# A change to a kernel

A Trainium2 kernel in raw Bass. Each change is traced through the code before it is run; then its result is given, and at the end why.

## The inputs

From the reference program:

~~~python
kernel_name = 'mk_prb_d1_jaxref_r8_59ca1d'
~~~

The reference program's inputs, by name, type and shape:

~~~text
L0_attn_x: float32 [4, 1024, 128]
L0_attn_Wq: float32 [128, 128]
L0_attn_bq: float32 [128]
L0_attn_Wk: float32 [128, 32]
L0_attn_bk: float32 [32]
L0_attn_Wv: float32 [128, 32]
L0_attn_bv: float32 [32]
L0_attn_Wo: float32 [128, 128]
L0_attn_bo: float32 [128]
L0_attn_g1: float32 [128]
L0_attn_b1: float32 [128]
L0_attn_Wf1: float32 [128, 512]
L0_attn_bf1: float32 [512]
L0_attn_Wf2: float32 [512, 128]
L0_attn_bf2: float32 [128]
L0_attn_g2: float32 [128]
L0_attn_b2: float32 [128]
L0_ffn_wqkv: float32 [2, 128, 1536]
L0_ffn_q_scale: float32 [2, 64]
L0_ffn_k_scale: float32 [2, 64]
L0_ffn_wo: float32 [2, 512, 128]
L0_ffn_ln_g: float32 [2, 128]
L0_ffn_ln_b: float32 [2, 128]
L0_ffn_w1: float32 [2, 128, 682]
L0_ffn_b1: float32 [2, 682]
L0_ffn_w2: float32 [2, 341, 128]
L0_ffn_b2: float32 [2, 128]
~~~

## The kernel

This version passes the check below. Parts that the changes do not touch are left out, as marked.

~~~python
from contextlib import ExitStack
import concourse.bass as bass
from concourse import mybir
F32 = mybir.dt.float32
F32R = mybir.dt.float32r
BF16 = mybir.dt.bfloat16
I32 = mybir.dt.int32
ALU = mybir.AluOpType
ACT = mybir.ActivationFunctionType
AX_X = mybir.AxisListType.X
P = 128
BATCH, T, D = 4, 1024, 128
TILES = T // P
CH = 512
CHUNKS = T // CH
TPC = CH // P
LAYERS = 2
A_KV, A_GRP, A_HD, A_WIN, A_FF = 4, 4, 8, 32, 4
B_H, B_HD, B_WIN = 8, 64, 64
B_QK = 2 * B_H * B_HD // P
HID = 341
# ... lines 22 to 28 left out
WA_N = 544
(V_G1, V_B1, V_G2, V_B2, V_BO, V_BF2, V_BVR, V_BQ, V_BQR, V_BK, V_BKR, V_BF1, V_BLK) = (
    0, 1, 2, 3, 4, 5, 6, 7, 8, 9, 10, 11, 15)
V_L = 19
(VL_G, VL_B, VL_B2, VL_QS, VL_B1) = (0, 1, 2, 3, 5)
VL_N = 11
# ... lines 35 to 41 stand in the diff
STAGES += [("out", 2)]
USE0 = {}
_n = 0
for _name, _k in STAGES:
    USE0[_name] = _n
# ... lines 47 to 60 stand in the diff
    if k == 6:
        return USE0[f"last{l}"]
    return USE0[f"ffn{l}"] + (6 + k if k < 2 else 7 + k)
def program(nc, x, wa, wo, wf1, wf2, wvr, vec, wb, wob, w1, w2, tabs, ident, center, ones, sum_heads, cbf, out):
    ctx = ExitStack()
    with ctx:
        def sb(name, shape, dt=F32):
            return ctx.enter_context(nc.sbuf_tensor(name, shape, dt))
        def sem(name):
            return ctx.enter_context(nc.semaphore(name))
# ... lines 71 to 76 left out
        wb_s = sb("wb_s", [P, LAYERS, 1536])
# ... lines 78 to 86 left out
        inv_norm = sb("inv_norm", [P, CHUNKS, TPC, 4, 4])
# ... lines 88 to 94 left out
        seln = cbf_s[0:24, o:o + 512]
# ... lines 96 to 102 left out
        hT = hTz[:, A_WIN:]
# ... lines 104 to 107 left out
        qk = sb("qk", [P, B_QK, T])
        vB = sb("vB", [P, TILES, B_H * B_HD])
        vS = sb("vS", [P, TILES, B_H * B_HD])
# ... lines 111 to 123 left out
        pm = vS[:, TILES - 2:TILES, :]
        ss = vS[:, TILES - 2:TILES, :]
        rT = sb("rT", [24, 2, CH], BF16)
        a_rec = sb("a_rec", [P, A_KV, A_W])
        gel = pm
        stat = sb("stat", [P, TILES, 6])
        mv = sb("mv", [P, TILES, 2])
        nw = sb("nw", [P, 4, 64])
        rsp = sb("rsp", [P, 2, TPC, 24], BF16)
# ... lines 133 to 136 left out
        bank = ctx.enter_context(nc.psum_tensor("bank", [P, 8, 512], F32))
# ... lines 138 to 143 left out
        s_load = sem("weights_loaded")
        first_x = sem("first_x_loaded")
        setup_v = sem("setup_vector")
        setup_p = sem("setup_pool")
        setup_mm = sem("setup_products")
        setup_link = sem("setup_step")
# ... lines 150 to 156 stand in the diff
        win_rec = sem("window_sums_inverted")
        win_norm = [sem("window_probs_scaled_vector"), sem("window_probs_scaled_pool")]
        win_turned = sem("window_probs_turned")
        win_laid = [sem("turned_probs_copied_vector"), sem("turned_probs_copied_scalar")]
        win_heads = sem("window_heads_ready")
        tok_norm = sem("tokens_normed")
        mm_full = sem("product_ready")
        drained = [sem(f"bank{b}_drained") for b in range(RING)]
        raw_rdy = sem("raw_copied")
        prod_rdy = sem("rotary_products")
        sum_rdy = sem("rotated")
        ss_done = sem("squares_summed")
        sums_copied = sem("sums_of_squares_copied")
        side_full = sem("norms_spread_aside")
        side_free = sem("keys_scaled_aside")
        sums_turned = sem("sums_of_squares_turned")
# ... lines 173 to 175 left out
        rt_rdy = sem("norms_copied")
        shift_rdy = sem("shifted")
# ... lines 178 to 209 left out
        def cc(c):
            return slice(c * CH, (c + 1) * CH)
# ... lines 212 to 258 left out
        with nc.Block() as block:
            @block.sync
            def _(sp):
                sp.dma_start(xn_tok[:, :, :], tokens(x, 0)).then_inc(first_x, 16)
                for dst, src in ((wa_s[:, :], wa), (vec_s[:, :], vec), (wo_s[:, :, :], wo), (wf1_s[:, :], wf1),
                                 (wvr_s, wvr), (w1_s[:, :, :], w1)):
                    sp.dma_start(dst, src).then_inc(s_load, 16)
                sp.dma_start(tab_s[:, 4:6, :], tabs[:, 4:6, :]).then_inc(tab_a_in, 16)
                sp.dma_start(wb_s[:, :, :], wb).then_inc(late_in, 16)
                sp.dma_start(tab_s[:, 0:4, :], tabs[:, 0:4, :]).then_inc(tab_b_in, 16)
# ... lines 269 to 276 left out
            def _(pool):
                pool.memset(vS[0:64, 0, :], 0.0).then_inc(setup_p, 1)
# ... lines 279 to 294 left out
            def _(dve):
# ... lines 296 to 307 left out
                dve.tensor_scalar(wa_s[:, :], wa_s[:, :], vec_s[:, V_G1:V_G1 + 1], None, ALU.mult).then_inc(setup_v, 1)
                dve.tensor_scalar(wf1_s[:, :], wf1_s[:, :], vec_s[:, V_G2:V_G2 + 1], None,
                                  ALU.mult).then_inc(setup_v, 1)
                for l in range(LAYERS):
                    g = V_L + l * VL_N + VL_G
                    dve.tensor_scalar(w1_s[:, l, :], w1_s[:, l, :], vec_s[:, g:g + 1], None,
                                      ALU.mult).then_inc(setup_v, 1)
# ... lines 315 to 317 left out
        def pair(br, c, k):
            return c * 2 + k if br < 0 else 4 + br * 16 + c * 8 + k
        def taken(eng, i):
            eng.wait_ge(drained[i % RING], i // RING + 1)
        def use_wait(eng, i):
            if i >= RING:
                eng.wait_ge(drained[i % RING], i // RING)
# ... lines 325 to 332 stand in the diff
        def apart_at(c, j):
            return qZ[:, c * CH // A_WIN:(c + 1) * CH // A_WIN, j, :]
        def query_norm(t):
            return inv_norm[:, t // TPC, t % TPC, :, 2:4]
        def wide(ap):
            return ap.unsqueeze(2).to_broadcast([P, 4, P])
        with nc.Fori(0, BATCH) as b:
            with nc.Block() as block:
                out_b = tokens(out, b)
                @block.sync
                def _(sp):
                    sp.wait_ge(tok_norm, TILES)
                    sp.wait_ge(mm_full, 4)
                    sp.dma_start(xn_tok[:, :, :], tokens(x, b + 1)).then_inc(next_in, 16)
                    for jb in range(LAYERS * CHUNKS * B_QK):
                        l, slot = jb // (CHUNKS * B_QK), jb % 4
                        sp.wait_ge(raw_rdy, RAW0[l] + jb % (CHUNKS * B_QK) + 1)
                        if jb >= 4:
# ... lines 351 to 366 stand in the diff
                        sp.wait_ge(out_rdy, c + 1)
                        sp.dma_start(out_b[:, c * TPC:(c + 1) * TPC, :],
                                     x_tok[:, c * TPC:(c + 1) * TPC, :]).then_inc(out_done, 16)
                    sp.wait_ge(out_done, 16 * CHUNKS)
                @block.gpsimd
                def _(pool):
# ... lines 373 to 378 left out
                    for br in (-1, 0, 1):
                        for c in range(CHUNKS):
                            for k in range(2 if br < 0 else B_QK):
                                j = pair(br, c, k)
                                if br < 0:
                                    taken(pool, USE0["a_proj"] + c * 4 + 2 * k)
                                    taken(pool, USE0["a_proj"] + c * 4 + 2 * k + 1)
                                    dst = sq[:, c, :] if k else kD[:, cc(c)]
                                else:
                                    continue
                                pool.tensor_tensor(dst, pc[:, j % 2, :], ps_[:, j % 2, :],
                                                   ALU.add).then_inc(sum_rdy, 1)
                        for t in range(TILES if br >= 0 else 0):
                            n = on(br, t)
                            pool.wait_ge(win_rec, n + 1)
                            p = prob[:, t % 2, 1, :, :]
                            pool.tensor_tensor(p, p, wide(recb[:, t % 2, 1, :]), ALU.mult).then_inc(win_norm[1], 1)
                @block.tensor
                def _(pe):
                    def product(i, parts, signal=True):
                        use_wait(pe, i)
                        m = parts[0][0].shape[1]
                        n = parts[0][1].shape[1]
                        for q, (lhs, rhs) in enumerate(parts):
                            mm = pe.matmul(bank[0:m, i % RING, 0:n], lhs, rhs, start=(q == 0),
                                           stop=(q == len(parts) - 1))
                        mm.then_inc(mm_full, 1)
                    def group_scores(n, pieces):
                        if n == 0:
                            pe.wait_ge(sum_rdy, pair(-1, CHUNKS - 1, 0) + 1)
# ... lines 409 to 477 left out
                    def group_out():
# ... lines 479 to 481 left out
                        for j in range(A_GRP):
                            for w in range(4):
                                r = slice(32 * w, 32 * w + 32)
                                mm = pe.matmul(bank[:, (u + w) % RING, 0:TILES * A_WIN], wo_s[r, j, :],
                                               OT[r, :, j * A_WIN:(j + 1) * A_WIN], start=(j == 0),
                                               stop=(j == A_GRP - 1), skip_group_check=True)
                                if j == A_GRP - 1:
                                    mm.then_inc(mm_full, 1)
                    def window_scores(l, t):
                        if t >= 2:
                            pe.wait_ge(win_exp, 2 * on(l, t - 1))
# ... lines 493 to 504 stand in the diff
                                      skip_group_check=True)
                        for h in range(4):
                            for half in range(2):
                                q0 = t * P + 64 * half
                                w = min(q0, B_WIN) + 64
                                for g in range(2):
                                    r = slice(64 * g, 64 * g + 64)
                                    mm = pe.matmul(dst[64 * half:64 * half + 64, g, (h + 1) * P - w:(h + 1) * P],
                                                   qk[r, h, q0:q0 + 64], qk[r, 4 + h, q0 + 64 - w:q0 + 64],
                                                   start=False, stop=(h == 3), skip_group_check=True)
                        mm.then_inc(win_scored, 1)
                    def window_turn(l, t):
                        for g in range(2):
                            pe.wait_ge(win_norm[g], on(l, t) + 1)
# ... lines 519 to 525 stand in the diff
                            mm.then_inc(win_turned, 1)
                    def window_weigh(l, t):
# ... lines 528 to 534 stand in the diff
                            for half in range(2):
                                for g in range(2):
                                    v = (vB if half else vS)[:, t, (2 * h + g) * B_HD:(2 * h + g + 1) * B_HD]
                                    mm = pe.matmul(head_bank[1][64 * g:64 * g + 64,
                                                                    h * P + 64 * half:h * P + 64 * half + 64],
                                                   v, probT[:, t % 2, g, h, 64 * half:64 * half + 64],
                                                   start=True, stop=True, skip_group_check=True)
                        mm.then_inc(win_heads, 1)
                    def window_attention(l):
                        for t in range(TILES):
                            if 1 < t + 1 < TILES:
# ... lines 546 to 550 left out
                            if t == 6:
                                pe.wait_ge(on_rdy, on(l, TPC))
                                for f in range(4):
                                    mm = pe.matmul(early, wob_s[:, l, f, :], oT[:, f, cc(0)], start=(f == 0),
                                                   stop=(f == 3))
                                mm.then_inc(early_sum, 1)
                            if t == 7:
                                pe.wait_ge(shift_rdy, l * 4 + 3)
                                pe.matmul(early, center_s[:, :], hT[:, cc(0)], start=True, stop=True)\
                                  .then_inc(early_cen, 1)
                        window_weigh(l, TILES - 2)
                        window_turn(l, TILES - 1)
                        window_weigh(l, TILES - 1)
# ... lines 564 to 569 left out
                    def ln_mean(name):
                        for c in range(CHUNKS):
                            taken(pe, USE0[name] + c)
                            product(USE0[f"{name}_mean"] + c,
                                    [(ones_s[:, 0:P], (oT[:, 1, cc(c)] if name == "a_ln" else sq[:, c, :]))])
# ... lines 575 to 584 left out
                    for c in range(CHUNKS):
                        for w in range(2):
                            i = USE0["in"] + 2 * c + w
                            use_wait(pe, i)
                            if w:
                                pe.wait_ge(tok_norm, (c + 1) * TPC)
# ... lines 591 to 594 left out
                            mm.then_inc(mm_full, 1)
                    u = USE0["a_proj"]
                    for c in range(CHUNKS):
                        taken(pe, USE0["in"] + 2 * c + 1)
                        for k, (w0, w1_) in enumerate(((WA_K, WA_KR), (WA_Q, WA_QR))):
                            product(u + c * 4 + 2 * k, [(wa_s[:, w0:w0 + P], hT[:, cc(c)])])
                            product(u + c * 4 + 2 * k + 1, [(wa_s[:, w1_:w1_ + P], hT[:, cc(c)])])
                    for wp in range(T // (2 * A_WIN)):
                        for half in range(2):
                            at = (2 * wp + half) * A_WIN
                            mm = pe.matmul(head_bank[0][64 * half:64 * half + 64, wp * 32:(wp + 1) * 32],
                                           hTz[:, at:at + 2 * A_WIN], wa_s[:, WA_V:WA_V + 32], start=True, stop=True,
# ... lines 607 to 610 left out
                    layernorm("a_ln", lambda c: aT[:, cc(c)],
                              lambda c: [taken(pe, USE0["a_wo"] + w) for w in range(4)])
                    pe.wait_ge(late_in, 16 * 4)
                    for l in range(LAYERS):
                        def sum_squares(c, part):
                            for m in range(4):
                                k = 4 * part + m
                                taken(pe, qk_use(l, c, k))
                                mm = pe.matmul(bank[32 * m:32 * m + 32, 4 + c, :], sum_s[:, part, :], sq[:, m, :],
                                               start=(part == 0), stop=(part == 1), skip_group_check=True)
                            mm.then_inc(ss_done, 1)
                        def turn_sums(c):
                            pe.wait_ge(sums_copied, l * CHUNKS + c + 1)
                            for tt in range(TPC):
                                mm = pe.transpose(bank[:, 4 + c, tt * P:(tt + 1) * P],
                                                  ss[:, c, tt * P:(tt + 1) * P], ident_s[:, :])
                            mm.then_inc(sums_turned, 1)
                        def turn_norms(c):
                            pe.wait_ge(rsp_rdy, l * CHUNKS + c + 1)
                            for tt in range(TPC):
# ... lines 631 to 672 stand in the diff
                        a_hidden(l, 0)
                        pe.wait_ge(shift_rdy, l * 4 + 4)
                        product(USE0[f"ln{l}"], [(center_s[:, :], hT[:, cc(1)])])
                        a_hidden(l, 1)
                        taken(pe, USE0[f"ln{l}"])
                        product(USE0[f"ln{l}_mean"], [(ones_s[:, 0:P], sq[:, 1, :])])
                        a_output(l)
                        def mlp_hidden(c, tiles):
                            pe.wait_ge(hn_rdy, (l + 1) * CHUNKS + c + 1)
                            for f in tiles:
                                start, w = HID_T[f]
                                for part in range(2):
                                    at = part * HID + start
                                    product(ffn_use(l, c, 2 * f + part), [(w1_s[:, l, at:at + w], hT[:, cc(c)])])
                        def mlp_output(c):
                            for f in range(3):
                                taken(pe, ffn_use(l, c, 2 * f))
                            product(ffn_use(l, c, 6), [(w2_s[0:w, l, f, :], oT[0:w, f, cc(c)])
# ... lines 691 to 695 left out
                        if l == 0:
                            pe.wait_ge(shift_rdy, 5)
                            for k in range(3):
                                at = qk_tile(k) * P
                                product(qk_use(1, 0, k), [(wb_s[:, 1, at:at + P], hT[:, cc(0)])])
                        mlp_output(1)
                    for c in range(CHUNKS):
# ... lines 703 to 709 left out
                        mm.then_inc(mm_full, 1)
                @block.scalar
                def _(act):
                    def attention():
                        def probs(n):
                            act.wait_ge(a_less, n + 1)
                            act.activation(a_prob[:, n % 4, :], a_prob[:, n % 4, :], ACT.Exp,
                                           scale=A_HD ** -0.5).then_inc(a_exp, 1)
                        def lay(n):
# ... lines 719 to 721 left out
                            act.activation(a_probT[:, n % 4, :], turn_bank[n % 2], ACT.Copy).then_inc(a_laid, 1)
                        def rows(quarter):
                            act.wait_ge(a_heads, A_KV * (quarter + 1))
                            act.activation(H_sb[:, quarter % 2, :], head_bank[quarter % 2], ACT.Copy).then_inc(a_rows, 1)
                        def keep(quarter):
                            act.wait_ge(a_back, quarter + 1)
                            act.activation(OT[:, 2 * quarter:2 * quarter + 2, :],
                                           head_bank[quarter % 2][:, 0:2 * P].rearrange("p (t q) -> p t q", t=2),
                                           ACT.Copy).then_inc(a_kept, 1)
# ... lines 731 to 739 left out
                    def copy_norms(l, c):
                        act.wait_ge(rt_full, l * CHUNKS + c + 1)
                        act.activation(rT[:, c, :], bank[0:24, 6 + c, 0:256].bitcast(BF16), ACT.Copy).then_inc(rt_rdy, 1)
                    def window_probs(l, t):
# ... lines 744 to 746 left out
                        for h in range(4):
                            ins = act.activation(prob[:, t % 2, 0, h, :], s_bank[t % 2][:, 0, h * P:(h + 1) * P],
                                                 ACT.Exp, bias=negb[:, t % 2, 0, h:h + 1],
                                                 scale=query_norm(t)[:, h, 0:1],
                                                 accum_out=sumb[:, t % 2, 0, h:h + 1])
                        ins.then_inc(win_exp, 1)
                        for h in range(4):
                            ins = act.activation(prob[:, t % 2, 1, h, :], s_bank[t % 2][:, 1, h * P:(h + 1) * P],
                                                 ACT.Exp, bias=negb[:, t % 2, 1, h:h + 1],
                                                 scale=query_norm(t)[:, h, 1:2])
                        ins.then_inc(win_exp, 1)
                    def window_lay(l, t):
# ... lines 759 to 761 left out
                        act.activation(probT[:, t % 2, 1, :, :], turn_bank[1].rearrange("p (h q) -> p h q", h=4),
                                       ACT.Copy).then_inc(win_laid[1], 1)
                    def window_out(l, t):
                        act.wait_ge(win_heads, on(l, t) + 1)
                        act.activation(oT[:, :, t * P:(t + 1) * P],
                                       head_bank[1].rearrange("p (f q) -> p f q", f=4), ACT.Copy).then_inc(on_rdy, 1)
# ... lines 768 to 785 left out
                    def layernorm(name):
                        for c in range(CHUNKS):
                            i = USE0[name] + c
                            centred, square, _, _ = ln_buffers(name, c)
                            act.wait_ge(mm_full, i + 1)
                            act.activation(centred, bank[:, i % RING, :], ACT.Copy).then_inc(raw_rdy, 1)
                            act.activation(square, bank[:, i % RING, :], ACT.Square).then_inc(drained[i % RING], 1)
                    def ln_root(name):
                        u = USE0[f"{name}_mean"]
                        for c in range(CHUNKS):
                            act.wait_ge(mm_full, u + c + 1)
                            act.activation(ln_buffers(name, c)[2], bank[:, (u + c) % RING, :], ACT.Ln,
                                           bias=eps_s[:, 0:1]).then_inc(drained[(u + c) % RING], 1)
                        for c in range(CHUNKS):
                            taken(act, u + c)
                            _, _, log, root = ln_buffers(name, c)
                            act.activation(root, log, ACT.Exp, scale=-0.5).then_inc(rstd_rdy, 1)
                    def a_hidden(c, half):
                        for q in range(2):
                            i, f = USE0[f"a_hid{c}{half}"] + q, 2 * half + q
                            act.wait_ge(mm_full, i + 1)
                            act.activation(oT[:, f, cc(c)], bank[:, i % RING, :], ACT.Gelu,
                                           bias=bias[:, V_BF1 + f:V_BF1 + f + 1]).then_inc(drained[i % RING], 1)
                    for c in range(CHUNKS):
                        for w in range(2):
                            i = USE0["in"] + 2 * c + w
                            act.wait_ge(mm_full, i + 1)
                            act.activation(xc(c) if w == 0 else hT[:, cc(c)], bank[:, i % RING, :], ACT.Copy)\
                               .then_inc(drained[i % RING], 1)
                    def apart(c):
                        act.wait_ge(sum_rdy, pair(-1, c, 1) + 1)
                        for j in range(2):
                            ins = act.activation(apart_at(c, j), sq[:, c, :].rearrange("p (w q) -> p w q", q=A_WIN), ACT.Identity,
                                                 scale=vec_s[:, V_BLK + j:V_BLK + j + 1])
# ... lines 820 to 823 left out
                    for half in range(2):
                        r = slice(64 * half, 64 * half + 64)
                        act.activation(vbd[r, :, :, A_E * half:A_E * half + A_HD],
                                       head_bank[0][r, :].rearrange("p (w g d) -> p w g d", g=A_KV, d=A_HD),
                                       ACT.Copy).then_inc(a_vlaid, 1)
                    apart(1)
# ... lines 830 to 835 stand in the diff
                                jb = j - 4
                                act.wait_ge(mm_full, i + 1)
                                if jb >= 4:
                                    act.wait_ge(prod_rdy, jb - 3)
                                g = V_L + l * VL_N + VL_QS + qk_tile(k) // 4
                                act.activation(raw[:, jb % 4, :], bank[:, i % RING, :], ACT.Identity,
                                               scale=vec_s[:, g:g + 1]).then_inc(raw_rdy, 1)
                                if jb >= 4:
# ... lines 844 to 864 stand in the diff
                        act.wait_ge(mm_full, i + 1)
                        act.activation(sq[:, 3, :], bank[:, i % RING, :], ACT.Copy)
                        act.activation(sq[:, 1, :], bank[:, i % RING, :], ACT.Square).then_inc(drained[i % RING], 1)
                        a_hidden(l, 1)
                        i = USE0[f"ln{l}_mean"]
                        act.wait_ge(early_mean, l + 1)
                        act.activation(pc[:, 0, :], early, ACT.Ln, bias=eps_s[:, 0:1]).then_inc(early_log, 1)
                        act.wait_ge(mm_full, i + 1)
                        act.activation(pc[:, 1, :], bank[:, i % RING, :], ACT.Ln,
                                       bias=eps_s[:, 0:1]).then_inc(drained[i % RING], 1)
                        act.wait_ge(early_log, l + 1)
                        act.activation(ps_[:, 0, :], pc[:, 0, :], ACT.Exp, scale=-0.5).then_inc(rstd_rdy, 1)
                        taken(act, i)
                        act.activation(ps_[:, 1, :], pc[:, 1, :], ACT.Exp, scale=-0.5).then_inc(rstd_rdy, 1)
                        for c in range(CHUNKS):
                            for f, (s, w) in enumerate(HID_T):
                                i = ffn_use(l, c, 2 * f + 1)
                                n = (l * CHUNKS + c) * 3 + f
                                act.wait_ge(mm_full, i + 1)
                                before = c * 3 + f - 2
                                if before >= 0:
                                    taken(act, ffn_use(l, before // 3, 2 * (before % 3)))
                                bc = V_L + l * VL_N + VL_B1 + 3 + f
                                act.activation(gel[0:w, n % 2, :], bank[0:w, i % RING, :], ACT.Gelu,
                                               bias=bias[0:w, bc:bc + 1]).then_inc(drained[i % RING], 1)
                @block.vector
                def _(dve):
                    link = linker(dve, v_link)
                    def rotated(l, c, k):
                        if k < 0:
                            c, k = c - 1, k + B_QK
                        j = pair(l, c, k)
                        if j == 4:
                            dve.wait_ge(mm_full, USE0["a_wo"] + 4)
# ... lines 899 to 901 left out
                        dve.tensor_tensor(qk[:, qk_tile(k), cc(c)], pc[:, j % 2, :], ps_[:, j % 2, :],
                                          ALU.add).then_inc(sum_rdy, 1)
                    def rotate(br, c, k, i, ct, st):
                        j = pair(br, c, k)
                        A = br < 0
                        if j >= 2:
                            dve.wait_ge(sum_rdy, j - 1)
                        if A:
                            bq, bqr = (V_BQ, V_BQR) if k else (V_BK, V_BKR)
                            dve.wait_ge(mm_full, i + 1)
                            dve.scalar_tensor_tensor(pc[:, j % 2, :], bank[:, i % RING, :], bias[:, bq:bq + 1], ct,
                                                     ALU.add, ALU.mult).then_inc(drained[i % RING], 1)
                            dve.wait_ge(mm_full, i + 2)
                            dve.scalar_tensor_tensor(ps_[:, j % 2, :], bank[:, (i + 1) % RING, :],
                                                     bias[:, bqr:bqr + 1], st, ALU.add, ALU.mult)\
                               .then_inc(drained[(i + 1) % RING], 1)
                        else:
                            jb = j - 4
                            dve.wait_ge(raw_rdy, RAW0[br] + c * 8 + k + 1)
# ... lines 921 to 923 left out
                            dve.wait_ge(rot_rdy[jb % 4], 32 * (jb // 4 + 1))
                            dve.tensor_tensor(ps_[:, j % 2, :], rot[:, jb % 4, :], st, ALU.mult).then_inc(prod_rdy, 1)
                    def attention():
# ... lines 927 to 936 left out
                        def even(quarter):
# ... lines 938 to 942 left out
                            dve.tensor_tensor(O_sb[:, quarter % 2, :, :, :].rearrange("p w g d -> p g w d"),
                                              o[:, :, :, 0:A_HD],
                                              a_rec[:, :, :].unsqueeze(3).to_broadcast([P, A_KV, A_W, A_HD]),
                                              ALU.mult).then_inc(a_even, 1)
# ... lines 947 to 954 left out
                    def window_maxima(l, t):
# ... lines 956 to 961 left out
                        dve.tensor_tensor(b_, b_, query_norm(t).rearrange("p h g -> p g h"), ALU.mult).then_inc(win_max, 1)
# ... lines 963 to 968 left out
                    def window_scale(l, t):
# ... lines 970 to 973 left out
                        dve.tensor_tensor(p, p, wide(recb[:, t % 2, 0, :]), ALU.mult).then_inc(win_norm[0], 1)
# ... lines 975 to 992 left out
                    def layernorm(name):
                        for c in range(CHUNKS):
# ... lines 995 to 1001 left out
                            dve.tensor_tensor(dst, centred, root, ALU.mult).then_inc(hn_rdy, 1)
                    def shift(c):
                        dve.tensor_copy(hT[0:64, cc(c)], xT[0:64, 1 + c * CH:1 + (c + 1) * CH])
                        dve.tensor_copy(hT[64:128, cc(c)], xT[64:128, c * CH:(c + 1) * CH]).then_inc(shift_rdy, 1)
                    for t in range(TILES):
                        dve.tensor_scalar(h_tok[:, t, :], xn_tok[:, t, :], xn_stat[:, t, 0:1], xn_stat[:, t, 1:2],
                                          ALU.subtract, ALU.mult).then_inc(tok_norm, 1)
                    u = USE0["a_proj"]
                    def apart(c):
                        dve.wait_ge(sum_rdy, pair(-1, c, 1) + 1)
                        for j in range(2, 4):
                            ins = dve.tensor_scalar(apart_at(c, j), sq[:, c, :].rearrange("p (w q) -> p w q", q=A_WIN), vec_s[:, V_BLK + j:V_BLK + j + 1],
                                                    None, ALU.mult)
                        ins.then_inc(q_apart[1], 1)
                    dve.wait_ge(tab_a_in, 16)
                    for j in range(4):
                        c, k = divmod(j, 2)
                        rotate(-1, c, k, u + c * 4 + 2 * k, tab_s[:, 4, cc(c)], tab_s[:, 5, cc(c)])
# ... lines 1020 to 1022 left out
                    for c in range(CHUNKS):
                        shift(c)
                    for w in range(4):
                        i = USE0["a_wo"] + w
                        dve.wait_ge(mm_full, i + 1)
                        dst, src = (z.rearrange("p (t w q) -> p t w q", w=4, q=A_WIN)[:, :, w, :]
                                    for z in (aT[:, :], xT[:, 1:1 + T]))
                        dve.scalar_tensor_tensor(dst, bank[:, i % RING, 0:TILES * A_WIN].rearrange("p (t q) -> p t q", t=TILES),
                                                 bias[:, V_BO:V_BO + 1], src, ALU.add, ALU.add)\
                           .then_inc(drained[i % RING], 1)
                    dve.wait_ge(tab_b_in, 16)
                    for l in range(LAYERS):
                        vl = V_L + l * VL_N
                        def norms(c):
                            dve.wait_ge(sums_turned, l * CHUNKS + c + 1)
                            y = inv_norm[:, c, :, :, :].rearrange("p t k e -> p (t k) e")
                            inv_root(dve, link, bank[:, 4 + c, :].rearrange("p (t e) -> p t e", e=32)[:, :, 0:4], 1e-24,
                                     ALU.max, 64, y)
                            y = inv_norm[:, c, :, :, 0:2]
                            r_ = nw[:, 2, 0:32].rearrange("p (t k e) -> p t k e", t=TPC, k=4)
                            part = [rsp[:, c, :, 8 * m:8 * (m + 1)].rearrange("p t (k e) -> p t k e", k=4) for m in range(3)]
                            link(dve.tensor_copy(part[0], y))
# ... lines 1045 to 1077 stand in the diff
                        dve.tensor_tensor(xc(1), bank[:, i % RING, :], xc(1), ALU.add).then_inc(drained[i % RING], 1)
                        taken(dve, i)
                        shift(1)
                        if l == 0:
                            dve.wait_ge(next_in, 16)
                            norm_tokens(dve, link)
# ... lines 1084 to 1086 left out
                        dve.wait_ge(mm_full, i + 1)
                        dve.scalar_tensor_tensor(aT[:, cc(l)], bank[:, i % RING, :], vec_s[:, V_BF2:V_BF2 + 1],
                                                 aT[:, cc(l)], ALU.add, ALU.add).then_inc(drained[i % RING], 1)
                        layernorm(f"ln{l}")
                        def gated(c, tiles):
                            for f in tiles:
                                w = HID_T[f][1]
                                i = ffn_use(l, c, 2 * f)
                                n = (l * CHUNKS + c) * 3 + f
                                dve.wait_ge(mm_full, i + 1)
                                taken(dve, i + 1)
                                bc = vl + VL_B1 + f
                                dve.scalar_tensor_tensor(oT[0:w, f, cc(c)], bank[0:w, i % RING, :],
                                                         bias[0:w, bc:bc + 1], gel[0:w, n % 2, :], ALU.add,
                                                         ALU.mult).then_inc(drained[i % RING], 1)
                        def mlp_sum(c):
                            i = ffn_use(l, c, 6)
                            dve.wait_ge(mm_full, i + 1)
                            dve.scalar_tensor_tensor(xc(c), bank[:, i % RING, :],
                                                     vec_s[:, vl + VL_B2:vl + VL_B2 + 1], xc(c), ALU.add,
                                                     ALU.add).then_inc(drained[i % RING], 1)
# ... lines 1108 to 1110 left out
                            else:
                                dve.tensor_tensor(aT[:, cc(c)], aT[:, cc(c)], xc(c), ALU.add).then_inc(fin_rdy, 1)
# ... lines 1113 to 1118 left out
                    for c in range(CHUNKS):
                        i = USE0["out"] + c
                        dve.wait_ge(mm_full, i + 1)
                        tt = slice(c * TPC, (c + 1) * TPC)
                        dve.tensor_tensor(x_tok[:, tt, :], bank[:, i % RING, :].rearrange("p (t d) -> p t d", d=D),
                                          x_tok[:, tt, :], ALU.add).then_inc(out_rdy, 1)
# ... lines 1125 to 1128 left out
def host_constants():
# ... lines 1130 to 1171 left out
    seln = np.zeros((P, 4, P), f)
# ... lines 1173 to 1242 left out
~~~

## The check

Each version is built for the chip and then run in the instruction-level simulator with its race detector on. The run must end, and the outputs must be finite and agree with the reference within bounds. A version can fail by a data race, a semaphore race, a deadlock, NaN or inf, wrong values, a read of memory that it has not written, or a refusal by the build. The simulator fills memory that was never written with NaN and refuses most reads of bytes that still belong to an earlier tile.

## Change 1, to the kernel above

~~~diff
--- before.py
+++ after.py
@@ -35,7 +35,7 @@
 V_N = V_L + LAYERS * VL_N
 STAGES = [("in", 4), ("a_proj", 8), ("a_wo", 4), ("a_ln", 2)]
 for _l in range(LAYERS):
-    STAGES += [(f"qk{_l}0", 8 if _l == 0 else 5)] + [("a_ln_mean", 2)] * (_l == 0) + [(f"v{_l}0", 4), (f"qk{_l}1", 12), (f"v{_l}1", 4)]
+    STAGES += [(f"qk{_l}0", 8 if _l == 0 else 5)] + [("a_ln_mean", 2)] * (_l == 0) + [(f"mix{_l}", 16)]
     STAGES += [(f"wo{_l}", 1), (f"a_hid{_l}0", 2), (f"ln{_l}", 1), (f"a_hid{_l}1", 2),
                (f"ln{_l}_mean", 1), (f"a_out{_l}", 1), (f"ffn{_l}", 13)]
     STAGES += [("ahead", 3)] * (_l == 0) + [(f"last{_l}", 1)]
@@ -47,14 +47,15 @@
     _n += _k
 RING = 4
 def qk_use(l, c, k):
-    if l and c == 0:
+    if c:
+        return USE0[f"mix{l}"] + 2 * k
+    if l:
         return USE0["ahead"] + k if k < 3 else USE0[f"qk{l}{c}"] + k - 3
-    return USE0[f"qk{l}{c}"] + (k if c == 0 or k < 4 else 4 + 2 * (k - 4))
+    return USE0[f"qk{l}{c}"] + k
 def qk_tile(k):
     return (k + 4) % B_QK
-def norm_use(l, c, k):
-    assert c == 0
-    return USE0[f"qk{l}1"] + 4 + 2 * k + 1
+def values_use(l, t):
+    return USE0[f"mix{l}"] + 2 * t + 1
 def ffn_use(l, c, k):
     if c == 0:
         return USE0[f"ffn{l}"] + (k if k < 6 else 8)
@@ -150,7 +151,7 @@
         first = s_load.num
         x_in = sem("x_loaded")
         next_in = sem("next_x_loaded")
-        v_shifted = sem("values_shifted")
+        v_shifted = [sem(f"values_shifted{c}") for c in range(CHUNKS)]
         win_scored = sem("window_scores_ready")
         win_max = sem("window_maxima_ready")
         win_exp = sem("window_probs_ready")
@@ -325,8 +326,8 @@
         h_tok = oT[:, 0, :].rearrange("p (t d) -> p t d", d=D)
         def ln_n(name, c):
             return {"a_ln": 0, "ln0": 1, "ln1": 2}[name] * CHUNKS + c
-        def values_use(br, t):
-            return USE0[f"v{br}{t // TPC}"] + t % TPC
+        def side_n(l, c, k):
+            return (l * CHUNKS + c) * 4 + k
         RAW0 = {0: 2, 1: 2 + 16}
         def on(l, t):
             return l * TILES + t
@@ -351,16 +352,17 @@
                             sp.wait_ge(prod_rdy, jb - 3)
                         for r in range(2):
                             sp.dma_start(rot[r::2, slot, :], raw[1 - r::2, slot, :]).then_inc(rot_rdy[slot], 16)
-                        if jb % B_QK == B_QK - 1:
-                            c = jb // B_QK % CHUNKS
-                            for t in range(c * TPC, (c + 1) * TPC):
-                                taken(sp, values_use(l, t))
+                        if jb % (CHUNKS * B_QK) == CHUNKS * B_QK - 1:
                             if l:
                                 sp.wait_ge(win_heads, on(l, 0))
-                            t0, t1 = c * TPC, (c + 1) * TPC
-                            sp.dma_start(vS[64:128, t0:t1, :], vB[0:64, t0:t1, :]).then_inc(v_shifted, 16)
-                            u1 = min(t1, TILES - 1)
-                            sp.dma_start(vS[0:64, t0 + 1:u1 + 1, :], vB[64:128, t0:u1, :]).then_inc(v_shifted, 16)
+                            for c in range(CHUNKS):
+                                t0, t1 = c * TPC, (c + 1) * TPC
+                                for t in range(t0, t1):
+                                    taken(sp, values_use(l, t))
+                                sp.wait_ge(sums_turned, l * CHUNKS + c + 1)
+                                sp.dma_start(vS[64:128, t0:t1, :], vB[0:64, t0:t1, :]).then_inc(v_shifted[c], 16)
+                                u1 = min(t1, TILES - 1)
+                                sp.dma_start(vS[0:64, t0 + 1:u1 + 1, :], vB[64:128, t0:u1, :]).then_inc(v_shifted[c], 16)
                     sp.wait_ge(win_heads, LAYERS * TILES)
                     sp.dma_start(x_tok[:, :, :], tokens(x, b)).then_inc(x_in, 16)
                     for c in range(CHUNKS):
@@ -493,12 +495,10 @@
                         elif t == 0:
                             for i in range(USE0[f"wo{l}"] - RING, USE0[f"wo{l}"]):
                                 taken(pe, i)
-                            for k in range(4):
-                                pe.wait_ge(sum_rdy, pair(l, 0, k) + 1)
-                            taken(pe, norm_use(l, 0, 3))
+                            pe.wait_ge(side_free, side_n(l, 0, 3) + 1)
                             pe.wait_ge(sum_rdy, pair(l, 1, B_QK - 1) + 1)
                         if t == TPC:
-                            pe.wait_ge(side_free, l * 4 + 4)
+                            pe.wait_ge(side_free, side_n(l, 1, 3) + 1)
                         dst = s_bank[t % 2]
                         for g in range(2):
                             pe.matmul(dst[:, g, :], identb, wmask[t == 0], start=True, stop=False,
@@ -519,7 +519,7 @@
                             if on(l, t):
                                 pe.wait_ge(win_laid[g], on(l, t))
                             if t == 0:
-                                pe.wait_ge(side_free, l * 4 + 4)
+                                pe.wait_ge(side_free, side_n(l, 1, 3) + 1)
                             for h in range(4):
                                 mm = pe.transpose(turn_bank[g][:, h * P:(h + 1) * P], prob[:, t % 2, g, h, :],
                                                   ident_s[:, :])
@@ -528,7 +528,7 @@
                         for g in range(2):
                             pe.wait_ge(win_laid[g], on(l, t) + 1)
                         taken(pe, values_use(l, t))
-                        pe.wait_ge(v_shifted, 32 * (l * CHUNKS + t // TPC + 1))
+                        pe.wait_ge(v_shifted[t // TPC], 32 * (l + 1))
                         if on(l, t):
                             pe.wait_ge(on_rdy, on(l, t))
                         for h in range(4):
@@ -631,42 +631,46 @@
                                 mm = pe.transpose(bank[0:24, 6 + c, tt * 64:(tt + 1) * 64].bitcast(BF16),
                                                   rsp[:, c, tt, :], identb)
                             mm.then_inc(rt_full, 1)
-                        def spread_norms(c, tiles):
+                        def spread_norms(c, k):
+                            n = side_n(l, c, k)
                             pe.wait_ge(rt_rdy, l * CHUNKS + c + 1)
-                            for k in tiles:
-                                product(norm_use(l, c, k), [(seln[:, k * P:(k + 1) * P], rT[:, c, :])])
-                        def spread_aside():
-                            pe.wait_ge(rt_rdy, l * CHUNKS + 2)
-                            for k in range(4):
-                                if k >= 2:
-                                    pe.wait_ge(side_free, l * 4 + k - 1)
-                                pe.matmul(bank[:, 4 + 2 * (k % 2), :], seln[:, k * P:(k + 1) * P], rT[:, 1, :], start=True,
-                                          stop=True).then_inc(side_full, 1)
-                        for c in range(CHUNKS):
-                            pe.wait_ge(shift_rdy, l * 4 + c + 1)
-                            for k in range(B_QK):
-                                u, at = qk_use(l, c, k), qk_tile(k) * P
-                                if l == 0 or c or k >= 3:
-                                    product(u, [(wb_s[:, l, at:at + P], hT[:, cc(c)])])
-                                if k == 5:
-                                    sum_squares(c, 0)
-                                if c and k == 3:
-                                    turn_norms(0)
-                                if c and k >= 4:
-                                    spread_norms(0, (k - 4,))
-                            if l == 0 and c == 0:
-                                ln_mean("a_ln")
-                            for tt in range(TPC):
-                                t = c * TPC + tt
-                                product(USE0[f"v{l}{c}"] + tt, [(hT[:, t * P:(t + 1) * P], wb_s[:, l, 1024:1536])])
-                                if tt == 0:
-                                    sum_squares(c, 1)
-                                if tt == 1:
-                                    turn_sums(c)
+                            if c or k >= 2:
+                                pe.wait_ge(side_free, n - 1)
+                            pe.matmul(bank[:, 4 + 2 * (k % 2), :], seln[:, k * P:(k + 1) * P], rT[:, c, :], start=True,
+                                      stop=True).then_inc(side_full, 1)
+                        def values(t):
+                            product(values_use(l, t), [(hT[:, t * P:(t + 1) * P], wb_s[:, l, 1024:1536])])
+                        pe.wait_ge(shift_rdy, l * 4 + 1)
+                        for k in range(B_QK):
+                            at = qk_tile(k) * P
+                            if l == 0 or k >= 3:
+                                product(qk_use(l, 0, k), [(wb_s[:, l, at:at + P], hT[:, cc(0)])])
+                            if k == 5:
+                                sum_squares(0, 0)
+                        if l == 0:
+                            ln_mean("a_ln")
+                        pe.wait_ge(shift_rdy, l * 4 + 2)
+                        for k in range(B_QK):
+                            at = qk_tile(k) * P
+                            product(qk_use(l, 1, k), [(wb_s[:, l, at:at + P], hT[:, cc(1)])])
+                            if k == 0:
+                                sum_squares(0, 1)
+                            if k == 1:
+                                turn_sums(0)
+                            if k == 4:
+                                sum_squares(1, 0)
+                                turn_norms(0)
+                            if k >= 5:
+                                spread_norms(0, k - 5)
+                            values(k)
+                        spread_norms(0, 3)
+                        sum_squares(1, 1)
+                        turn_sums(1)
                         window_scores(l, 0)
                         window_scores(l, 1)
                         turn_norms(1)
-                        spread_aside()
+                        for k in range(4):
+                            spread_norms(1, k)
                         window_attention(l)
                         pe.wait_ge(on_rdy, on(l, TILES))
                         product(USE0[f"wo{l}"], [(wob_s[:, l, f, :], oT[:, f, cc(1)]) for f in range(4)])
@@ -830,6 +834,9 @@
                     attention()
                     layernorm("a_ln")
                     for l in range(LAYERS):
+                        def copy_sums(c):
+                            act.wait_ge(ss_done, (l * CHUNKS + c + 1) * 2)
+                            act.activation(ss[:, c, :], bank[:, 4 + c, :], ACT.Copy).then_inc(sums_copied, 1)
                         for c in range(CHUNKS):
                             for k in range(B_QK):
                                 i, j = qk_use(l, c, k), pair(l, c, k)
@@ -844,21 +851,21 @@
                                     act.wait_ge(ss_done, jb // 4)
                                 act.activation(sq[:, jb % 4, :], bank[:, i % RING, :], ACT.Square)\
                                    .then_inc(drained[i % RING], 1)
-                                if c and k == 3:
+                                if c == 0:
+                                    continue
+                                if k == 0:
+                                    copy_sums(0)
+                                if k == 4:
                                     copy_norms(l, 0)
-                            if l == 0 and c == 0:
-                                ln_root("a_ln")
-                            for tt in range(TPC):
-                                i, t = USE0[f"v{l}{c}"] + tt, c * TPC + tt
-                                if tt == 0:
-                                    act.wait_ge(ss_done, (l * CHUNKS + c + 1) * 2)
-                                    act.activation(ss[:, c, :], bank[:, 4 + c, :], ACT.Copy)\
-                                       .then_inc(sums_copied, 1)
+                                i = values_use(l, k)
                                 act.wait_ge(mm_full, i + 1)
                                 if l:
                                     act.wait_ge(win_heads, on(l, 0))
-                                act.activation(vB[:, t, :], bank[:, i % RING, :], ACT.Copy)\
+                                act.activation(vB[:, k, :], bank[:, i % RING, :], ACT.Copy)\
                                    .then_inc(drained[i % RING], 1)
+                            if l == 0 and c == 0:
+                                ln_root("a_ln")
+                        copy_sums(1)
                         window_attention(l)
                         a_hidden(l, 0)
                         i = USE0[f"ln{l}"]
@@ -1045,33 +1052,29 @@
                             link(dve.tensor_tensor(r_, y, part[0], ALU.subtract))
                             link(dve.tensor_copy(part[1], r_))
                             dve.tensor_tensor(part[2], r_, part[1], ALU.subtract).then_inc(rsp_rdy, 1)
-                        def scale(c, tiles):
-                            for k in tiles:
-                                i = norm_use(l, c, k)
-                                dve.wait_ge(sum_rdy, pair(l, c, k) + 1)
-                                dve.wait_ge(mm_full, i + 1)
-                                z = qk[:, qk_tile(k), cc(c)]
-                                dve.tensor_tensor(z, bank[:, i % RING, :], z, ALU.mult)\
-                                   .then_inc(drained[i % RING], 1)
+                        def scale(c, k):
+                            dve.wait_ge(side_full, side_n(l, c, k) + 1)
+                            dve.wait_ge(sum_rdy, pair(l, c, k) + 1)
+                            z = qk[:, qk_tile(k), cc(c)]
+                            dve.tensor_tensor(z, bank[:, 4 + 2 * (k % 2), :], z, ALU.mult).then_inc(side_free, 1)
                         for c in range(CHUNKS):
                             for k in range(B_QK):
-                                if c and k == 0:
+                                if c and k == 2:
                                     norms(0)
-                                if c and k >= 4:
-                                    scale(0, (k - 4,))
+                                if c and k >= 6:
+                                    scale(0, k - 6)
                                 r = 2 if k < 4 else 0
                                 rotate(l, c, k, qk_use(l, c, k), tab_s[:, r, cc(c)], tab_s[:, r + 1, cc(c)])
                             if l == 0 and c == 0:
                                 layernorm("a_ln")
+                        scale(0, 2)
                         rotated(l, 1, B_QK - 1)
+                        scale(0, 3)
                         norms(1)
                         window_maxima(l, 0)
                         window_maxima(l, 1)
                         for k in range(4):
-                            dve.wait_ge(side_full, l * 4 + k + 1)
-                            dve.wait_ge(sum_rdy, pair(l, 1, k) + 1)
-                            z = qk[:, qk_tile(k), cc(1)]
-                            dve.tensor_tensor(z, bank[:, 4 + 2 * (k % 2), :], z, ALU.mult).then_inc(side_free, 1)
+                            scale(1, k)
                         window_attention(l)
                         i = USE0[f"wo{l}"]
                         dve.wait_ge(mm_full, i + 1)
~~~

### Trace

1. Diff by hunk.
- STAGES: `v{l}0`(4) + `qk{l}1`(12) + `v{l}1`(4) becomes `mix{l}`(16).
- `qk_use`, `values_use`: chunk 1 products take even mix uses, values odd ones. `norm_use` goes.
- `v_shifted` becomes two semaphores. `side_n` is new.
- SP: both value shifts move to the end of each layer's 16 rotations, with a wait on `sums_turned`.
- `window_scores`, `window_turn`, `window_weigh`: new thresholds on `side_free` and `v_shifted`.
- PE layer body: values interleaved, chunk 0 norms spread through banks 4 and 6.
- ACT: `copy_sums`, values inside the chunk 1 loop.
- DVE: `scale` from the side banks, `norms(0)` at k=2.

2. Numbering. in 0-3, a_proj 4-11, a_wo 12-15, a_ln 16-17, qk00 18-25, a_ln_mean 26-27, mix0 28-43, wo0 44. It was 48 before; both give bank 0, so later ring banks stay put. PE issues `product(qk_use(l,1,k))` = 28+2k, then `values(k)` = 29+2k, so `mm_full` counts match. In layer 1, ahead(3), last0(1), qk10(5), mix1(16) are also issued in number order. ACT drains 28+2k, then 29+2k; each bank's drained count rises in use order.

3. Does PE stall for ever in chunk 1, layer 0? At k=0: product 28, `sum_squares(0, 1)` waits for the squares of chunk 0 k=4..7, which ACT makes before chunk 1; `ss_done`=2. ACT at k=0 has jb=8 and waits `ss_done` 2 before its square, then `copy_sums(0)` (also 2), then value 0. At k=1 PE's `turn_sums(0)` waits `sums_copied` 1, which ACT gives before needing value 0. DVE `norms(0)` comes before rotate k=2 and waits `sums_turned` 1; met.

4. Middle trip, k=4. Product 36 needs use 32 drained (k=2). ACT raw for jb=10 needs `prod_rdy` 7, for jb=12 needs 9, so jb=8 must be rotated; DVE does jb=8 and 9 before `norms(0)`. PE `sum_squares(1, 0)` needs squares of k=0..3, present, and gives `ss_done` 3, which ACT's jb=12 square needs. `turn_norms(0)` waits `rsp_rdy` 1 from `norms(0)`. ACT `copy_norms(l, 0)` follows its k=4 square, and PE's value 4 follows `turn_norms`. No circle.

5. k=5..7 and after. `spread_norms(0,0)` waits `rt_rdy` 1 only, giving `side_full` 1. DVE `scale(0,0)` stands before rotate k=6. PE at k=7 issues spread 2 with `side_free` >= 1; DVE gets there after rotate k=5, whose raw ACT supplies with `prod_rdy` 10. Spread 3 waits 2, from `scale(0,1)` at DVE k=7, after rotate k=6, whose raw needs only product 40. Then `scale(0,2)`, `rotated`, `scale(0,3)` meet `side_full` 3 and 4. `sum_squares(1,1)` gives `ss_done` 4; `copy_sums(1)` waits (0+1+1)*2=4. `norms(1)` then gets `sums_turned` 2. Closed.

6. Are banks 4 and 6 overwritten under a reader? Bank 4 held the turned sums read by `norms(0)`; PE has passed `rsp_rdy` before spread 0. Bank 6 held the norms' transpose read by ACT; `rt_rdy` orders spread 1. Spread 2 waits for scale 0, spread 3 for scale 1. Chunk 1: n=4 waits 3 (scale 2, bank 4), n=5 waits 4 (scale 3, bank 6), n=6 waits 5, n=7 waits 6. Same-bank reuse is always after the DVE read. In layer 1, n=8 and 9 have no `side_free` wait, but the bank has since been rewritten behind its own waits, as just listed. The Trainium skill's page on PSUM makes an overlap of two engines in one bank and quadrant a collision; none is found.

7. Accumulation of the sums. Bank 4 gets part 0 at chunk 0 k=5 and part 1 at chunk 1 k=0; bank 5 gets part 0 at k=4 and part 1 after the loop. Between, PE writes banks 0-3, or 4 and 6 for bank 5's span. By the PSUM page a starting matmul clears its own bank only, so bank 5's partial sum survives. The four m matmuls lie in separate quadrants.

8. `ss` is `vS[:, 6:8, :]`. Could the shift DMA overwrite it before PE turns it? Chunk 0 writes tiles 0..3 in the upper half and 1..4 in the lower. Chunk 1 writes 4..7 and 5..7, after `sp.wait_ge(sums_turned, l * CHUNKS + c + 1)` = 2 in layer 0, 4 in layer 1; both transposes have read `ss` then. `taken` on values 0..7 orders the reads of `vB`. The DMA destinations are disjoint.

9. `gel` shares those tiles. `copy_sums(0)` of layer 1 waits `ss_done` 6, issued by PE after `mlp_output(1)`, which took every gated use. DVE's reads of `gel` are finished.

10. `v_shifted`. Each chunk's semaphore gets 32 per layer, and PE waits 32*(l+1). Layer 1 DMAs start after `win_heads` 9, past all layer 0 waits, so no later DMA can fill an earlier count. ACT's layer 1 writes of `vB` keep the `win_heads` wait. The per-batch clear is in left-out lines; the new semaphore stands amid those already declared.

11. Scores. `window_scores(l, 0)` takes uses 40..43, waits `side_free` l*8+4 (chunk 0 keys scaled) and the last `sum_rdy`. At t=4 and the first turn it waits l*8+8. DVE runs `scale(1,k)` after `window_maxima(l, 1)`, and PE issues its spreads after both first scores. `copy_norms(l, 1)` is not printed, but its wait value is unchanged.

12. Other operands. `scale` reads one PSUM and one SBUF input, legal for DVE. `values(0..3)` read `hT` chunk 0 later than before; its next rewrite belongs to the early path, whose first product comes at t=6 of the window attention, after them on PE. `ln_root` stays after ACT's chunk 0 loop, matching PE's `ln_mean`. `seln` and `rT[:, 0]` are ready by `rt_rdy`.

13. Weighing. Counts, ring numbers, banks and aliases agree in both layers, with no fault found. The riskiest new access is the late shift into `vS` tiles 6 and 7 over `ss`, closed by SP's wait on `sums_turned`. What remains uncertain is aliasing and semaphore clearing in left-out lines. The forecast is a pass.

Verdict before the run: it passes the check (chance of passing: 86 in 100).

### Result

The version passed the check. It also gave the right result on a Trainium2 chip.

## Why change 1 passed

A near version failed with a semaphore race:

~~~text
SemaphoreRace: PE (I-1204) waits for semaphore $111 values_shifted >= 32, which can be met by SP (I-341) (incremented it to 16), SP (I-342) (incremented it to 32) and also by SP (I-348) (incremented it to 48), SP (I-349) (incremented it to 64): on hardware the wait may pass after either.
~~~

From that version to this one:

~~~diff
--- before.py
+++ after.py
@@ -152,5 +152,5 @@
         x_in = sem("x_loaded")
         next_in = sem("next_x_loaded")
-        v_shifted = sem("values_shifted")
+        v_shifted = [sem(f"values_shifted{c}") for c in range(CHUNKS)]
         win_scored = sem("window_scores_ready")
         win_max = sem("window_maxima_ready")
@@ -361,7 +361,7 @@
                                     taken(sp, values_use(l, t))
                                 sp.wait_ge(sums_turned, l * CHUNKS + c + 1)
-                                sp.dma_start(vS[64:128, t0:t1, :], vB[0:64, t0:t1, :]).then_inc(v_shifted, 16)
+                                sp.dma_start(vS[64:128, t0:t1, :], vB[0:64, t0:t1, :]).then_inc(v_shifted[c], 16)
                                 u1 = min(t1, TILES - 1)
-                                sp.dma_start(vS[0:64, t0 + 1:u1 + 1, :], vB[64:128, t0:u1, :]).then_inc(v_shifted, 16)
+                                sp.dma_start(vS[0:64, t0 + 1:u1 + 1, :], vB[64:128, t0:u1, :]).then_inc(v_shifted[c], 16)
                     sp.wait_ge(win_heads, LAYERS * TILES)
                     sp.dma_start(x_tok[:, :, :], tokens(x, b)).then_inc(x_in, 16)
@@ -529,5 +529,5 @@
                             pe.wait_ge(win_laid[g], on(l, t) + 1)
                         taken(pe, values_use(l, t))
-                        pe.wait_ge(v_shifted, 32 * (l * CHUNKS + t // TPC + 1))
+                        pe.wait_ge(v_shifted[t // TPC], 32 * (l + 1))
                         if on(l, t):
                             pe.wait_ge(on_rdy, on(l, t))
~~~

In the changed code SP issues both value-shift pairs together at the end of each layer's rotations. Between the chunk 0 pair and the chunk 1 pair it waits only on `taken(sp, values_use(l, t))` and `sums_turned`. Neither says that the first pair has landed, so all four DMAs can be in flight at once.

In the near version all four raised one `v_shifted`. The message shows PE I-1204 waiting for `values_shifted >= 32`. SP I-341 and I-342 can meet it, and so can I-348 and I-349. By their counts, 16 and 32 and then 48 and 64, these are the chunk 0 pair and the chunk 1 pair of layer 0. The Trainium skill's page on DMA gives the rule: two DMAs in flight that share a semaphore can fill each other's count, and only the full count means landed. PE could then read `vS` tiles 0 to 3 before their shift was complete.

Here `v_shifted = [sem(f"values_shifted{c}") for c in range(CHUNKS)]` separates the pairs, and PE waits with `pe.wait_ge(v_shifted[t // TPC], 32 * (l + 1))`. Each semaphore gets exactly 2 * 16 = 32 per layer, so the layer 0 wait needs both DMAs of its own chunk in full. Across layers, `sp.wait_ge(win_heads, on(l, 0))`, which is 8, holds the layer 1 DMAs until all eight layer 0 tiles are weighed.

The trace in hindsight. The forecast was right. Step 10 decided it: it counted 32 per chunk and layer and closed reuse across layers. It did not say why one shared count would fail between the two chunks of one layer, which is what the near version shows.

Step 10 is false in "start after `win_heads` 9": `on(1, 0)` is 8, still past every layer 0 wait. Step 5 is false in "whose raw needs only product 40": at jb=14 `act.wait_ge(prod_rdy, jb - 3)` also asks for 11, which DVE reaches by rotating k=2, before k=6.

The per-batch clearing and the left-out aliases were open doubts. The check reported no fault there, and the chip run gave the right result.

To carry over. When DMAs that were issued at separate points are moved next to each other, check whether two groups in flight share a semaphore on which a consumer waits for a partial total. Give each group its own semaphore, and check that its next reuse is ordered behind the earlier wait or behind the increments which that wait counts.
